# A change to a kernel

A Trainium2 kernel in raw Bass. Each change is traced through the code before it is run; then its result is given, and at the end why.

## The inputs

From the reference program:

~~~python
kernel_name = 'mk_adj_resnorm_d2_adj_r2_6af5ce'
_drawn_inputs = setup_inputs
def setup_inputs(seed: int=0):
    np.random.seed(seed)
    _w = jnp.asarray
    def _rec_inputs():
        import jax
        import jax.numpy as jnp
        _gk = jax.random.key(seed)
        x = -0.000929 + 1 * jax.random.normal(jax.random.fold_in(_gk, 1), (8, 2048, 64), jnp.float32)
        _a = jax.random.bernoulli(jax.random.fold_in(_gk, 2), 0.00390625, (8, 2048, 2048))
        _a = jnp.logical_or(_a, jnp.swapaxes(_a, -1, -2))
        _a = jnp.logical_or(_a, jnp.eye(2048, dtype=bool))
        _af = _a.astype(jnp.float32)
        _af = _af * jax.random.uniform(jax.random.fold_in(_gk, 3), (8, 2048, 2048), jnp.float32, 0.05, 1)
        adj = _af
        return (x, adj)
    x, adj = _rec_inputs()
    def _L0_gnn_setup():
        import jax, jax.numpy as jnp
        import numpy as np
        B, N, C, R = (4, 2048, 64, 16)
        EPS = 1e-12
        key = jax.random.key(seed)
        k_x, k_w, k_u = jax.random.split(key, 3)
        x = jax.random.normal(k_x, (B, N, C), dtype=jnp.float32)
        W = jax.random.uniform(k_w, (B, N, N), dtype=jnp.float32)
        U = 0.01 * jax.random.normal(k_u, (N, R), dtype=jnp.float32)
        w_scale = jnp.asarray(1.0, dtype=jnp.float32)
        return {'x': x, 'W': W, 'U': U, 'w_scale': w_scale}
    _L0_gnn_all = _L0_gnn_setup()
    _L0_gnn_in = {k: v for k, v in _L0_gnn_all.items() if k in ('U', 'w_scale')}
    del _L0_gnn_all
    def _L1_gnn_setup():
        import jax, jax.numpy as jnp
        import numpy as np
        B, N, F_IN, F_OUT = (128, 256, 64, 64)
        key = jax.random.key(seed)
        k1, k2, k3, k4 = jax.random.split(key, 4)
        stdv = 1.0 / np.sqrt(F_OUT)
        inp = jax.random.normal(k1, (B, N, F_IN), dtype=jnp.float32)
        adj = jax.random.uniform(k2, (B, N, N), dtype=jnp.float32)
        weight = jax.random.uniform(k3, (F_IN, F_OUT), minval=-stdv, maxval=stdv, dtype=jnp.float32)
        bias = jax.random.uniform(k4, (F_OUT,), minval=-stdv, maxval=stdv, dtype=jnp.float32)
        return {'input': inp, 'adj': adj, 'weight': weight, 'bias': bias}
    _L1_gnn_all = _L1_gnn_setup()
    _L1_gnn_in = {k: v for k, v in _L1_gnn_all.items() if k in ('weight', 'bias')}
    del _L1_gnn_all
    return {'x': x, 'adj': adj, 'L0_gnn_U': _L0_gnn_in['U'], 'L0_gnn_w_scale': _L0_gnn_in['w_scale'], 'L1_gnn_weight': _L1_gnn_in['weight'], 'L1_gnn_bias': _L1_gnn_in['bias']}
def setup_inputs(seed=0):
    import zlib
    import numpy as np
    out = dict(_drawn_inputs(seed))
    spreads = {}
    factors = {'L0_gnn_U': 64.0}
    for name, (base, spread) in spreads.items():
        noise = np.random.default_rng([zlib.crc32(name.encode()), seed]).standard_normal(out[name].shape)
        drawn = base * np.exp(spread * noise) if base else spread * noise
        out[name] = jnp.asarray(drawn.astype(out[name].dtype))
    for name, factor in factors.items():
        out[name] = (out[name] * factor).astype(out[name].dtype)
    return out
~~~

## The kernel

This version passes the check below.

~~~python
from contextlib import ExitStack
import concourse.bass as bass
from concourse import mybir
F32 = mybir.dt.float32
BF16 = mybir.dt.bfloat16
ALU = mybir.AluOpType
ACT = mybir.ActivationFunctionType
AX_X = mybir.AxisListType.X
P = 128
CHUNK = 4
CW = CHUNK * P
DEG_EPS = 1e-12
LN_EPS = 1e-5
LEFT_PARTS = (0, 0, 0, 1, 1, 1, 2, 2)
RIGHT_PARTS = (0, 1, 2, 0, 1, 2, 0, 1)
EARLY = 4
IN_MIX = 4
LEAD = 3
BEHIND = (0, 3, 0, 1, 1, 0, 0, 1, 0, 1, 0, 1, 0, 1, 1, 0, 0, 1, 1, 0, 1, 0, 1, 0, 1, 1, 0, 1, 0, 0, 1, 1, 0, 1, 0, 1, 1, 0, 1, 0)
NEXT_BY = (1, 2, 2)
STORE_AT = 2
BY_ONES = 2
CLEAR_AT = 1
LATE_ROOT = 6
ROOT_AT = 2
GATES = 4
PRODUCT_AT = 3
TURN_OUT_AT = 6
DEG_STEPS = 4
N0_STEPS = 11
N1_STEPS = 8
def build_chunks(T):
    return [(j, g, list(range(CHUNK * g, min(CHUNK * g + CHUNK, j + 1)))) for j in range(T) for g in range(j // CHUNK + 1)]
def mix_steps(T):
    out = []
    for g in range(T // CHUNK):
        blocks = range(CHUNK * g, CHUNK * g + CHUNK)
        rows = [(i, [j for j in blocks if j <= i], [j for j in blocks if j > i]) for i in range(T)]
        rows.sort(key=lambda r: 0 if not r[2] else 1 if not r[1] else 2)
        out.append(rows)
    return out
def window_plan(T, chunks):
    n = IN_MIX + LEAD
    plan = [("piece", IN_MIX), ("piece", IN_MIX + 1), ("turn", 0)] + [("piece", k) for k in range(IN_MIX + 2, n)]
    for c in range(len(chunks)):
        plan.append(("chunk", c))
        for _ in range(BEHIND[c]):
            plan.append(("piece", n))
            n += 1
    return plan, n
def graph_layers(nc, x, adj, u, w_scale, weight, bias, out):
    B, N, C = x.shape
    R = u.shape[1]
    T = N // P
    G = T // CHUNK
    chunks = build_chunks(T)
    NCH = len(chunks)
    mix = mix_steps(T)
    turned = [(g, i, tr) for g in range(G) for i, _, tr in mix[g] if tr]
    NTU = len(turned)
    first_turned = [min(n for n, step in enumerate(turned) if step[0] == g) for g in range(G)]
    spread_order = list(range(EARLY, T)) + list(range(EARLY))
    pieces = [(m, h) for m in spread_order for h in range(G // 2)]
    NP = len(pieces)
    ONES_FROM = T - BY_ONES
    SUMMED = sum(1 for j, g, _ in chunks if 0 < j < ONES_FROM and CHUNK * g < j)
    first_of_row = {}
    for c, (j, _, _) in enumerate(chunks):
        first_of_row.setdefault(j, c)
    adj_rows = adj.rearrange("b (r p) n -> b r p n", p=P)
    x_tiles = x.rearrange("b (t p) c -> b p t c", p=P)
    out_tiles = out.rearrange("b (t p) c -> b p t c", p=P)
    def place(row, par):
        return row if row >= EARLY or par == 0 else T + row
    def loads(row, b, t, n):
        again = row // CHUNK + 1
        return 16 * ((1 + again) * (b if row >= EARLY else t) + (1 if n == 1 else 1 + again))
    with ExitStack() as ctx:
        def sb(name, shape, dt=F32):
            return ctx.enter_context(nc.sbuf_tensor(name, shape, dt))
        def pb(name, shape, dt=F32):
            return ctx.enter_context(nc.psum_tensor(name, shape, dt))
        def sem(name):
            return ctx.enter_context(nc.semaphore(name))
        rows = sb("rows", [P, T + EARLY, N])
        xs = sb("xs", [P, 2, T, C])
        shared = sb("shared", [P, N])
        z = shared[:, 0:T * C].rearrange("p (t c) -> p t c", c=C)
        u_left = sb("u_left", [P, N], BF16)
        u_right = sb("u_right", [P, N], BF16)
        kt_last = sb("kt_last", [P, CW])
        kt = [shared[:, T * C:T * C + CW], shared[:, T * C + CW:T * C + 2 * CW], kt_last[:, :]]
        gate = sb("gate", [P, GATES, CW])
        yt = gate[:, 2:4]
        ut = sb("ut", [P, G // 2, CW])
        sums = sb("sums", [P, CW])
        square = sb("square", [P, T, C])
        part_a = square[:, CHUNK:2 * CHUNK]
        part_b = square[:, 2 * CHUNK:3 * CHUNK]
        ident = sb("ident", [P, P])
        ident_b = sb("ident_b", [P, P], BF16)
        ones = sb("ones", [P, 32])
        weight2 = sb("weight2", [P, P])
        bias_b = sb("bias_b", [P, 1, C])
        scale_b = sb("scale_b", [P, 1])
        row_sums = sb("row_sums", [P, T, G])
        row_sum = sb("row_sum", [P, T])
        deg = sb("deg", [P, T])
        deg_root = sb("deg_root", [P, T])
        d = sb("d", [P, T])
        d_out = sb("d_out", [P, T])
        n0_mean = sb("n0_mean", [P, CHUNK])
        n0_var = sb("n0_var", [P, 2, CHUNK])
        n0_root = sb("n0_root", [P, 2, CHUNK])
        n0_inv = sb("n0_inv", [P, CHUNK])
        n1_mean = sb("n1_mean", [P, T])
        n1_var = sb("n1_var", [P, T])
        n1_root = sb("n1_root", [P, T])
        n1_inv = sb("n1_inv", [P, T])
        one = sb("one", [P, 2])
        zero = sb("zero", [P, 1])
        ps_a = pb("ps_a", [P, 2, CW])
        ps_t = pb("ps_t", [P, 2, CW])
        ps_o = pb("ps_o", [P, 2, CW])
        ps_c = pb("ps_c", [P, CW])
        ps_v = pb("ps_v", [P, CW])
        u_in = rows[:, T + 2, 0:T * R].rearrange("p (t r) -> p t r", r=R)
        u_rest = rows[:, T + 2, 512:512 + T * R].rearrange("p (t r) -> p t r", r=R)
        u_rest2 = rows[:, T + 2, 1024:1024 + T * R].rearrange("p (t r) -> p t r", r=R)
        u_part = rows[:, T + 2, 1536:1536 + 3 * T * R // 2].bitcast(BF16).rearrange("p (s t r) -> p s t r", s=3, r=R)
        u_stack = rows[:, T + 3, :].bitcast(BF16).rearrange("p (e t s r) -> p e t s r", e=2, t=T, r=R)
        adj_in = [sem(f"adj_in{r}") for r in range(T + EARLY)]
        x_in = [sem("x_in0"), sem("x_in1")]
        u_in_done = sem("u_in_done")
        const_in = sem("const_in")
        ident_0 = sem("ident_0")
        ident_1 = sem("ident_1")
        weight_zero = sem("weight_zero")
        const_set = sem("const_set")
        u_split = sem("u_split")
        left_stacked = sem("left_stacked")
        u_turned = sem("u_turned")
        u_ready = sem("u_ready")
        gate_ready = sem("gate_ready")
        gate_done = sem("gate_done")
        flip_ready = sem("flip_ready")
        sum_done = sem("sum_done")
        acc_step = sem("acc_step")
        sums_zero = sem("sums_zero")
        k_done = sem("k_done")
        col_ready = sem("col_ready")
        col_out = sem("col_out")
        col_turned = sem("col_turned")
        deg_step = sem("deg_step")
        root_done = sem("root_done")
        z_ready = sem("z_ready")
        scale_done = sem("scale_done")
        kt_ready = sem("kt_ready")
        kt_done = sem("kt_done")
        kt_used = sem("kt_used")
        y_ready = sem("y_ready")
        y_out = sem("y_out")
        y_turned = sem("y_turned")
        n0_step = sem("n0_step")
        n0_rooted = sem("n0_rooted")
        x1_ready = sem("x1_ready")
        row_used = sem("row_used")
        u_out = sem("u_out")
        half_spread = sem("half_spread")
        o_ready = sem("o_ready")
        o_out = sem("o_out")
        f_ready = sem("f_ready")
        n1_step = sem("n1_step")
        n1_rooted = sem("n1_rooted")
        n1_read = sem("n1_read")
        out_ready = sem("out_ready")
        stored = sem("stored")
        def by_node(a):
            return a.rearrange("q (p t) -> q p t", t=T)
        def by_tile(ps):
            return ps[:, :, :].rearrange("p b n -> p (b n)").bitcast(BF16).rearrange("q (t p) -> q p t", t=T)
        block = ctx.enter_context(nc.Block())
        @block.sync
        def _(sp):
            def load_row(b, t, par, row):
                sp.dma_start(rows[:, place(row, par), :], adj_rows[b, row]).then_inc(adj_in[place(row, par)], 16)
            def store(b, par):
                sp.wait_ge(out_ready, b + 1)
                sp.dma_start(out_tiles[b], xs[:, par]).then_inc(stored, 16)
            def behind_the_mix(b, t, par, spread_before=True, last=False):
                if not last:
                    if spread_before:
                        sp.wait_ge(row_used, T * b)
                    else:
                        sp.wait_ge(u_ready, 2)
                    for row in range(EARLY):
                        load_row(b + 1, t + par, 1 - par, row)
                n = 0
                for g in range(G):
                    if g == STORE_AT and spread_before:
                        store(b - 1, 1 - par)
                    for h in range(g):
                        sp.wait_ge(kt_ready, NTU * b + first_turned[g] + CHUNK * (h + 1))
                        for row in range(CHUNK * g, CHUNK * g + CHUNK):
                            load_again(b, par, row, CHUNK * h, CHUNK * (h + 1))
                        while g == G - 1 and not last and n < NEXT_BY[h]:
                            load_next(b, t, par, n)
                            n += 1
                    sp.wait_ge(y_ready, G * b + g + 1)
                    for row in range(CHUNK * g, CHUNK * g + CHUNK):
                        load_again(b, par, row, CHUNK * g, row + 1)
            def load_again(b, par, row, lo, hi):
                sp.dma_start(rows[:, place(row, par), lo * P:hi * P], adj_rows[b, row][:, lo * P:hi * P]).then_inc(
                    adj_in[place(row, par)], 16)
            def load_next(b, t, par, n):
                sp.wait_ge(row_used, T * b + n + 1)
                load_row(b + 1, t + par, 1 - par, spread_order[n])
            def behind_the_spread(b, t, par, spread_before=True):
                for n in range(NEXT_BY[-1], T - EARLY):
                    load_next(b, t, par, n)
                if spread_before:
                    sp.wait_ge(stored, 16 * b)
                sp.dma_start(xs[:, 1 - par], x_tiles[b + 1]).then_inc(x_in[1 - par], 16)
            sp.dma_start(u_in, u.rearrange("(p t) r -> p t r", p=P)).then_inc(u_in_done, 16)
            for row in range(T):
                load_row(0, 0, 0, row)
            sp.dma_start(xs[:, 0], x_tiles[0]).then_inc(x_in[0], 16)
            behind_the_mix(0, 0, 0, spread_before=False)
            behind_the_spread(0, 0, 0, spread_before=False)
            with sp.Fori(0, B // 2 - 1) as t:
                behind_the_mix(2 * t + 1, t, 1)
                behind_the_spread(2 * t + 1, t, 1)
                behind_the_mix(2 * t + 2, t + 1, 0)
                behind_the_spread(2 * t + 2, t + 1, 0)
            behind_the_mix(B - 1, B // 2 - 1, 1, last=True)
            for h in range(G // 2):
                tiles = slice(h * T // 2, (h + 1) * T // 2)
                sp.wait_ge(out_ready, B + h)
                sp.dma_start(out_tiles[B - 1][:, tiles], xs[:, 0, tiles]).then_inc(stored, 16)
            sp.wait_ge(stored, 16 * (B + 1))
        @block.gpsimd
        def _(pool):
            pool.memset(ident[:, :], 0.0).then_inc(ident_0, 1)
            pool.wait_ge(ident_0, 1)
            pool.affine_select(out=ident[:, :], in_=ident[:, :], compare_op=ALU.not_equal, fill=1.0, base=0,
                               pattern=[[-1, P]], channel_multiplier=1).then_inc(ident_1, 1)
            def column_sums(b, par):
                base = SUMMED * b
                pool.wait_ge(sums_zero, b + 1)
                n = 0
                for c, (j, g, blocks) in enumerate(chunks):
                    w = P * len([i for i in blocks if i < j])
                    if j >= ONES_FROM or not w:
                        continue
                    pool.wait_ge(k_done, NCH * b + c + 1)
                    if n:
                        pool.wait_ge(acc_step, base + n)
                    acc = shared[:, g * CW:g * CW + w]
                    pool.tensor_tensor(acc, acc, rows[:, place(j, par), g * CW:g * CW + w], ALU.add).then_inc(acc_step, 1)
                    n += 1
            column_sums(0, 0)
            column_sums(1, 1)
            with pool.Fori(0, B // 2 - 1) as t:
                column_sums(2 * t + 2, 0)
                column_sums(2 * t + 3, 1)
        @block.tensor
        def _(pe):
            def build_chunk(b, t, par, c):
                j, g, blocks = chunks[c]
                w = P * len(blocks)
                buf = c % 2
                if c < 2:
                    if not (isinstance(b, int) and b == 0):
                        pe.wait_ge(y_out, G * b)
                else:
                    pe.wait_ge(gate_done, NCH * b + c - 1)
                pe.matmul(ps_a[:, buf, 0:w], u_left[:, j * P:(j + 1) * P], u_right[:, g * CW:g * CW + w],
                          start=True, stop=True).then_inc(gate_ready, 1)
                if first_of_row[j] == c:
                    pe.wait_ge(adj_in[place(j, par)], loads(j, b, t, 1))
                if c >= 2:
                    pe.wait_ge(sum_done, NCH * b + c - 1)
                for k, i in enumerate(blocks):
                    last = pe.transpose(ps_t[:, buf, k * P:(k + 1) * P],
                                        rows[:, place(i, par), j * P:(j + 1) * P], ident[:, :])
                last.then_inc(flip_ready, 1)
            def column_sums(b, par, j):
                if j == ONES_FROM:
                    pe.wait_ge(acc_step, SUMMED * (b + 1))
                    for g in range(G):
                        pe.matmul(ps_c[32 * g:32 * g + 32, :], ones[:, :], shared[:, g * CW:(g + 1) * CW],
                                  start=True, stop=False, skip_group_check=True)
                for g in range(G):
                    w = min(CW, (j - CHUNK * g) * P)
                    pe.wait_ge(k_done, NCH * b + first_of_row[j] + g + 1)
                    last = pe.matmul(ps_c[32 * g:32 * g + 32, 0:w], ones[:, :],
                                     rows[:, place(j, par), g * CW:g * CW + w],
                                     start=False, stop=(j == T - 1), skip_group_check=True)
                if j == T - 1:
                    last.then_inc(col_ready, 1)
            def turn_sums(b):
                pe.wait_ge(col_out, b + 1)
                if not (isinstance(b, int) and b == 0):
                    pe.wait_ge(n0_step, N0_STEPS * G * b)
                for k in range(CHUNK):
                    last = pe.transpose(ps_v[:, k * P:(k + 1) * P], sums[:, k * P:(k + 1) * P], ident[:, :])
                last.then_inc(col_turned, 1)
            def turn_k(b, par, n):
                g, i, tr = turned[n]
                if n < 2:
                    pe.wait_ge(k_done, NCH * b + NCH)
                else:
                    pe.wait_ge(kt_done, NTU * b + n - 1)
                for j in tr:
                    k = j - CHUNK * g
                    last = pe.transpose(ps_t[:, n % 2, k * P:(k + 1) * P],
                                        rows[:, place(j, par), i * P:(i + 1) * P], ident[:, :])
                last.then_inc(kt_ready, 1)
            def mix_batch(b, t, par, spread_before):
                n, half = 0, 0
                for g in range(G):
                    if g >= 2:
                        pe.wait_ge(y_out, G * b + g - 1)
                    started = [False, False]
                    for s, (i, nat, tr) in enumerate(mix[g]):
                        if g == 0:
                            pe.wait_ge(z_ready, G * b + i // CHUNK + 1)
                        parts = []
                        if tr:
                            lo = tr[0] - CHUNK * g
                            if n + 2 < NTU:
                                turn_k(b, par, n + 2)
                            parts.append((lo, len(tr), kt[n % 3][:, lo * P:(lo + len(tr)) * P], n))
                            n += 1
                        if nat:
                            lo = nat[0] - CHUNK * g
                            parts.append((lo, len(nat), rows[:, place(i, par), nat[0] * P:(nat[-1] + 1) * P], None))
                        for lo, k, moving, item in parts:
                            if item is not None:
                                pe.wait_ge(kt_done, NTU * b + item + 1)
                            assert started[half] or k == CHUNK
                            last = pe.matmul(ps_a[C * half:C * half + C, g % 2, lo * P:(lo + k) * P], z[:, i], moving,
                                             start=not started[half], stop=True, skip_group_check=True)
                            started[half] = True
                            half = 1 - half
                            if item is not None:
                                last.then_inc(kt_used, 1)
                        if s == 1 and g >= 1:
                            turn_y(b, g - 1)
                        if g == G - 1 and 2 <= s < IN_MIX + 2:
                            piece(b, t, par, s - 2)
                        if g == 0 and spread_before and s in (PRODUCT_AT, TURN_OUT_AT):
                            for h in range(G // 2):
                                (times_weight if s == PRODUCT_AT else turn_out)(b - 1, h)
                    last.then_inc(y_ready, 1)
            def turn_y(b, g):
                pe.wait_ge(y_out, G * b + g + 1)
                if g == 0:
                    pe.wait_ge(scale_done, b + 1)
                else:
                    pe.wait_ge(n0_step, N0_STEPS * (G * b + g))
                for k in range(CHUNK):
                    last = pe.transpose(ps_v[:, k * P:(k + 1) * P], yt[:, g % 2, k * P:(k + 1) * P], ident[:, :])
                last.then_inc(y_turned, 1)
            def piece(b, t, par, n):
                m, h = pieces[n]
                if n == 0 and not (isinstance(b, int) and b == 0):
                    pe.wait_ge(n1_read, 2 * b)
                if h == 0 or (isinstance(b, int) and b == B - 1):
                    pe.wait_ge(x1_ready, G * b + m // CHUNK + 1)
                    pe.wait_ge(adj_in[place(m, par)], loads(m, b, t, 2))
                for q in range(2):
                    g = 2 * h + q
                    last = pe.matmul(ps_o[C * q:C * q + C, h, :], xs[:, par, m, :],
                                     rows[:, place(m, par), g * CW:(g + 1) * CW],
                                     start=(m == spread_order[0]), stop=(m == spread_order[-1]), skip_group_check=True)
                if isinstance(b, int) and b == B - 1 and m == spread_order[-1]:
                    last.then_inc(half_spread, 1)
                elif h == G // 2 - 1:
                    last.then_inc(row_used, 1)
            def times_weight(b, h):
                pe.wait_ge(u_out, 2 * b + h + 1)
                pe.wait_ge(const_in, 64)
                pe.matmul(ps_o[:, h, :], weight2[:, :], ut[:, h, :], start=True, stop=True,
                          skip_group_check=True).then_inc(o_ready, 1)
            def turn_out(b, h):
                pe.wait_ge(o_out, 2 * b + h + 1)
                for k in range(CHUNK):
                    last = pe.transpose(ps_o[:, h, k * P:(k + 1) * P], ut[:, h, k * P:(k + 1) * P], ident[:, :])
                last.then_inc(f_ready, 1)
            plan, planned = window_plan(T, chunks)
            def window(b, t, par):
                for what, n in plan:
                    if what == "piece":
                        piece(b, t, par, n)
                    elif what == "turn":
                        turn_y(b, G - 1)
                    else:
                        build_chunk(b + 1, t + par, 1 - par, n)
                close_build(b + 1, 1 - par)
                for n in range(planned, NP):
                    piece(b, t, par, n)
            def close_build(b, par):
                for j in range(ONES_FROM, T):
                    column_sums(b, par, j)
                turn_k(b, par, 0)
                turn_k(b, par, 1)
                turn_sums(b)
            pe.wait_ge(const_set, 5)
            pe.wait_ge(left_stacked, 3)
            for e, ps in enumerate((ps_a, ps_t)):
                target = ps[:, :, :].rearrange("p b n -> p (b n)").bitcast(BF16)
                if e == 1:
                    pe.wait_ge(u_split, 5 + 3)
                for tt in range(T):
                    last = pe.transpose(target[:, tt * P:(tt + 1) * P],
                                        u_stack[:, e, tt].rearrange("p s r -> p (s r)"), ident_b[:, :])
                last.then_inc(u_turned, 1)
            pe.wait_ge(u_ready, 2)
            pe.wait_ge(ident_1, 1)
            for c in range(NCH):
                build_chunk(0, 0, 0, c)
            close_build(0, 0)
            mix_batch(0, 0, 0, False)
            window(0, 0, 0)
            with pe.Fori(0, B // 2 - 1) as t:
                mix_batch(2 * t + 1, t, 1, True)
                window(2 * t + 1, t, 1)
                mix_batch(2 * t + 2, t + 1, 0, True)
                window(2 * t + 2, t + 1, 0)
            mix_batch(B - 1, B // 2 - 1, 1, True)
            for h in range(G // 2):
                for k, n in enumerate(range(IN_MIX + h, NP, 2)):
                    piece(B - 1, B // 2 - 1, 1, n)
                    if k == 1 and h == 0:
                        turn_y(B - 1, G - 1)
                    if k == 1 and h == 1:
                        times_weight(B - 1, 0)
                    if k == 3 and h == 1:
                        turn_out(B - 1, 0)
            times_weight(B - 1, 1)
            turn_out(B - 1, 1)
        @block.scalar
        def _(act):
            def gates(b, spread):
                for c, (j, g, blocks) in enumerate(chunks):
                    w = P * len(blocks)
                    act.wait_ge(gate_ready, NCH * b + c + 1)
                    if c >= GATES:
                        act.wait_ge(k_done, NCH * b + c + 1 - GATES)
                    elif c == 2 and spread:
                        act.wait_ge(y_turned, G * b)
                    act.activation(gate[:, c % GATES, 0:w], ps_a[:, c % 2, 0:w], ACT.Sigmoid).then_inc(gate_done, 1)
                    if c == CLEAR_AT and spread:
                        clear_sums()
                    if c == ROOT_AT and spread:
                        root_n0(b - 1, G - 1)
            def degrees(b):
                act.activation(one[:, 1:2], one[:, 0:1], ACT.Sqrt)
                act.wait_ge(col_ready, b + 1)
                act.copy(sums[:, :], ps_c[:, :]).then_inc(col_out, 1)
                act.wait_ge(deg_step, DEG_STEPS * b + 3)
                act.activation(deg_root[:, :], deg[:, :], ACT.Sqrt).then_inc(root_done, 1)
            def spread_out(b):
                act.wait_ge(row_used, T * b + T)
                for h in range(G // 2):
                    act.copy(ut[:, h, :], ps_o[:, h, :]).then_inc(u_out, 1)
            def root_n0(b, g):
                act.wait_ge(n0_step, N0_STEPS * (G * b + g) + 10)
                act.activation(n0_root[:, g % 2, :], n0_var[:, g % 2, :], ACT.Sqrt).then_inc(n0_rooted, 1)
            def leave_out(b, h):
                act.wait_ge(o_ready, 2 * b + h + 1)
                act.copy(ut[:, h, :], ps_o[:, h, :]).then_inc(o_out, 1)
            def root_n1(run, tiles):
                act.wait_ge(n1_step, N1_STEPS * run + 7)
                act.activation(n1_root[:, tiles], n1_var[:, tiles], ACT.Sqrt).then_inc(n1_rooted, 1)
            def mix_batch(b, spread_before):
                def turn(n):
                    g, i, tr = turned[n]
                    lo, w = (tr[0] - CHUNK * g) * P, len(tr) * P
                    act.wait_ge(kt_ready, NTU * b + n + 1)
                    if n >= 3:
                        act.wait_ge(kt_used, NTU * b + n - 2)
                    act.copy(kt[n % 3][:, lo:lo + w], ps_t[:, n % 2, lo:lo + w]).then_inc(kt_done, 1)
                def leave(g):
                    act.wait_ge(y_ready, G * b + g + 1)
                    act.copy(yt[:, g % 2, :], ps_a[:, g % 2, :]).then_inc(y_out, 1)
                for n in range(NTU):
                    turn(n)
                    if n == 1 and spread_before:
                        for h in range(G // 2):
                            leave_out(b - 1, h)
                    for g in range(1, G):
                        if n == first_turned[g] + 1:
                            leave(g - 1)
                    if n == first_turned[1] + 5:
                        if spread_before:
                            root_n1(b - 1, slice(0, T))
                        root_n0(b, 0)
                    if n == first_turned[2] + 8:
                        root_n0(b, 1)
                    if n == first_turned[3] + LATE_ROOT:
                        root_n0(b, 2)
                leave(G - 1)
            def clear_sums():
                act.copy(shared[:, :], zero[:, :].to_broadcast([P, N])).then_inc(sums_zero, 1)
            def build(b, spread=True):
                gates(b, spread)
                degrees(b)
            act.wait_ge(weight_zero, 1)
            for q in range(2):
                half = slice(C * q, C * q + C)
                act.dma_start(weight2[half, half], weight).then_inc(const_in, 16)
            act.dma_start(bias_b[:, 0, :], bias.partition_broadcast(P)).then_inc(const_in, 16)
            act.dma_start(scale_b[:, :], w_scale.partition_broadcast(P)).then_inc(const_in, 16)
            act.wait_ge(u_split, 5)
            for part in range(3):
                slots = [s for s in range(len(LEFT_PARTS)) if LEFT_PARTS[s] == part]
                act.copy(u_stack[:, 0, :, slots[0]:slots[-1] + 1, :],
                         u_part[:, part].unsqueeze(2).to_broadcast([P, T, len(slots), R])).then_inc(left_stacked, 1)
            act.wait_ge(u_turned, 1)
            act.copy(by_node(u_left[:, :]), by_tile(ps_a)).then_inc(u_ready, 1)
            act.wait_ge(const_set, 5)
            clear_sums()
            build(0, spread=False)
            mix_batch(0, False)
            build(1)
            spread_out(0)
            with act.Fori(0, B // 2 - 1) as t:
                mix_batch(2 * t + 1, True)
                build(2 * t + 2)
                spread_out(2 * t + 1)
                mix_batch(2 * t + 2, True)
                build(2 * t + 3)
                spread_out(2 * t + 2)
            mix_batch(B - 1, True)
            root_n0(B - 1, G - 1)
            for h in range(G // 2):
                act.wait_ge(half_spread, h + 1)
                act.copy(ut[:, h, :], ps_o[:, h, :]).then_inc(u_out, 1)
                leave_out(B - 1, h)
                root_n1(B - 1 + h, slice(h * T // 2, (h + 1) * T // 2))
        @block.vector
        def _(dve):
            def build(b, par, spread=True):
                def add(c):
                    j, g, blocks = chunks[c]
                    w = P * len(blocks)
                    k = rows[:, place(j, par), g * CW:g * CW + w]
                    dve.wait_ge(flip_ready, NCH * b + c + 1)
                    dve.tensor_tensor(k, k, ps_t[:, c % 2, 0:w], ALU.add).then_inc(sum_done, 1)
                def multiply(c):
                    j, g, blocks = chunks[c]
                    w = P * len(blocks)
                    k = rows[:, place(j, par), g * CW:g * CW + w]
                    dve.wait_ge(gate_done, NCH * b + c + 1)
                    dve.wait_ge(sum_done, NCH * b + c + 1)
                    dve.scalar_tensor_tensor(k, k, 1.0, gate[:, c % GATES, 0:w], ALU.mult, ALU.mult,
                                             accum_out=row_sums[:, j, g:g + 1]).then_inc(k_done, 1)
                for c in range(NCH):
                    if c == 0:
                        add(c)
                    if c + 1 < NCH:
                        add(c + 1)
                    multiply(c)
                    if c == ROOT_AT and spread:
                        norm0_b(b - 1, 1 - par, G - 1)
            def degrees(b, t, par):
                base = DEG_STEPS * b
                dve.wait_ge(k_done, NCH * b + NCH)
                dve.tensor_reduce(row_sum[:, :], row_sums[:, :, :], AX_X, ALU.add).then_inc(deg_step, 1)
                dve.wait_ge(deg_step, base + 1)
                dve.wait_ge(col_turned, b + 1)
                col = ps_v[:, :].rearrange("p (k g r) -> p g k r", k=CHUNK, r=32)[:, :, :, 0]
                dve.tensor_tensor(deg[:, :].rearrange("p (g k) -> p g k", k=CHUNK),
                                  row_sum[:, :].rearrange("p (g k) -> p g k", k=CHUNK), col, ALU.add).then_inc(deg_step, 1)
                dve.wait_ge(deg_step, base + 2)
                dve.tensor_scalar(deg[:, :], deg[:, :], 0.5, DEG_EPS, ALU.mult, ALU.max).then_inc(deg_step, 1)
                dve.wait_ge(root_done, b + 1)
                dve.reciprocal(d[:, :], deg_root[:, :]).then_inc(deg_step, 1)
                dve.wait_ge(deg_step, base + 4)
                dve.wait_ge(x_in[par], 16 * t + 16)
                for g in range(G):
                    s = slice(CHUNK * g, CHUNK * g + CHUNK)
                    dve.tensor_tensor(z[:, s, :], xs[:, par, s, :],
                                      d[:, s].unsqueeze(2).to_broadcast([P, CHUNK, C]), ALU.mult).then_inc(z_ready, 1)
                dve.wait_ge(const_in, 64)
                dve.tensor_scalar(d_out[:, :], d[:, :], scale_b[:, 0:1], 0.5, ALU.mult, ALU.mult).then_inc(scale_done, 1)
                dve.wait_ge(scale_done, b + 1)
            def norm0_a(b, par, g):
                base = N0_STEPS * (G * b + g)
                step = [0]
                def link(ins):
                    step[0] += 1
                    ins.then_inc(n0_step, 1)
                    dve.wait_ge(n0_step, base + step[0])
                s = slice(CHUNK * g, CHUNK * g + CHUNK)
                xv = xs[:, par, s, :]
                y = ps_v[:, :].rearrange("p (k h c) -> p k h c", k=CHUNK, h=2)
                dv = d_out[:, s].unsqueeze(2).to_broadcast([P, CHUNK, C])
                sq = square[:, 0:CHUNK]
                dve.wait_ge(y_turned, G * b + g + 1)
                link(dve.tensor_tensor(part_a, y[:, :, 0, :], dv, ALU.mult))
                link(dve.tensor_tensor(part_b, y[:, :, 1, :], dv, ALU.mult))
                link(dve.tensor_tensor(part_a, part_a, part_b, ALU.add))
                link(dve.tensor_tensor(xv, xv, part_a, ALU.add))
                link(dve.tensor_reduce(n0_mean[:, :], xv, AX_X, ALU.add))
                link(dve.tensor_scalar(n0_mean[:, :], n0_mean[:, :], 1.0 / C, None, ALU.mult))
                link(dve.tensor_tensor(xv, xv, n0_mean[:, :].unsqueeze(2).to_broadcast([P, CHUNK, C]), ALU.subtract))
                link(dve.tensor_tensor(sq, xv, xv, ALU.mult))
                link(dve.tensor_reduce(n0_var[:, g % 2, :], sq, AX_X, ALU.add))
                link(dve.tensor_scalar(n0_var[:, g % 2, :], n0_var[:, g % 2, :], 1.0 / C, LN_EPS, ALU.mult, ALU.add))
            def norm0_b(b, par, g):
                s = slice(CHUNK * g, CHUNK * g + CHUNK)
                xv = xs[:, par, s, :]
                dve.wait_ge(n0_rooted, G * b + g + 1)
                dve.reciprocal(n0_inv[:, :], n0_root[:, g % 2, :]).then_inc(n0_step, 1)
                dve.wait_ge(n0_step, N0_STEPS * (G * b + g + 1))
                dve.tensor_tensor(xv, xv, n0_inv[:, :].unsqueeze(2).to_broadcast([P, CHUNK, C]),
                                  ALU.mult).then_inc(x1_ready, 1)
                dve.wait_ge(x1_ready, G * b + g + 1)
            def norm1_first(b, par, h, to):
                dve.wait_ge(f_ready, 2 * b + h + 1)
                x1, s = [xs[:, v, h * T // 2:(h + 1) * T // 2, :].rearrange("p (q k) c -> p k q c", k=CHUNK)
                         for v in (par, to)]
                f = ps_o[:, h, :].rearrange("p (k q c) -> p k q c", k=CHUNK, c=C)
                dve.tensor_tensor(s, x1, f, ALU.add).then_inc(n1_read, 1)
                dve.wait_ge(n1_read, 2 * b + h + 1)
            def norm1_a(run, par, tiles):
                step = [0]
                size = tiles.stop - tiles.start
                def link(ins):
                    step[0] += 1
                    ins.then_inc(n1_step, 1)
                    dve.wait_ge(n1_step, N1_STEPS * run + step[0])
                xv = xs[:, par, tiles]
                mean, var, sq = n1_mean[:, tiles], n1_var[:, tiles], square[:, tiles]
                link(dve.tensor_tensor(xv, xv, bias_b[:, :, :].to_broadcast([P, size, C]), ALU.add))
                link(dve.tensor_reduce(mean, xv, AX_X, ALU.add))
                link(dve.tensor_scalar(mean, mean, 1.0 / C, None, ALU.mult))
                link(dve.tensor_tensor(xv, xv, mean.unsqueeze(2).to_broadcast([P, size, C]), ALU.subtract))
                link(dve.tensor_tensor(sq, xv, xv, ALU.mult))
                link(dve.tensor_reduce(var, sq, AX_X, ALU.add))
                link(dve.tensor_scalar(var, var, 1.0 / C, LN_EPS, ALU.mult, ALU.add))
            def norm1_b(run, par, tiles):
                size = tiles.stop - tiles.start
                xv = xs[:, par, tiles]
                dve.wait_ge(n1_rooted, run + 1)
                dve.reciprocal(n1_inv[:, tiles], n1_root[:, tiles]).then_inc(n1_step, 1)
                dve.wait_ge(n1_step, N1_STEPS * (run + 1))
                dve.tensor_tensor(xv, xv, n1_inv[:, tiles].unsqueeze(2).to_broadcast([P, size, C]),
                                  ALU.mult).then_inc(out_ready, 1)
            def mix_batch(b, par, spread_before):
                if spread_before:
                    for h in range(G // 2):
                        norm1_first(b - 1, 1 - par, h, 1 - par)
                    norm1_a(b - 1, 1 - par, slice(0, T))
                for g in range(G):
                    norm0_a(b, par, g)
                    if g == 0 and spread_before:
                        norm1_b(b - 1, 1 - par, slice(0, T))
                    if g < G - 1:
                        norm0_b(b, par, g)
            dve.memset(weight2[:, :], 0.0).then_inc(weight_zero, 1)
            dve.memset(ones[:, :], 1.0).then_inc(const_set, 1)
            dve.memset(row_sums[:, :, :], 0.0).then_inc(const_set, 1)
            dve.memset(zero[:, :], 0.0).then_inc(const_set, 1)
            dve.memset(one[:, 0:1], 1.0).then_inc(const_set, 1)
            dve.wait_ge(ident_1, 1)
            dve.tensor_copy(ident_b[:, :], ident[:, :]).then_inc(const_set, 1)
            dve.wait_ge(const_set, 5)
            split = [0]
            def link(ins):
                split[0] += 1
                ins.then_inc(u_split, 1)
                dve.wait_ge(u_split, split[0])
            dve.wait_ge(u_in_done, 16)
            link(dve.tensor_copy(u_part[:, 0], u_in))
            link(dve.tensor_tensor(u_rest, u_in, u_part[:, 0], ALU.subtract))
            link(dve.tensor_copy(u_part[:, 1], u_rest))
            link(dve.tensor_tensor(u_rest2, u_rest, u_part[:, 1], ALU.subtract))
            link(dve.tensor_copy(u_part[:, 2], u_rest2))
            for lo in range(0, len(RIGHT_PARTS), 3):
                hi = min(lo + 3, len(RIGHT_PARTS))
                link(dve.tensor_copy(u_stack[:, 1, :, lo:hi, :],
                                     u_part[:, 0:hi - lo].rearrange("p s t r -> p t s r")))
            dve.wait_ge(u_turned, 2)
            dve.tensor_copy(by_node(u_right[:, :]), by_tile(ps_t)).then_inc(u_ready, 1)
            dve.wait_ge(u_ready, 2)
            build(0, 0, spread=False)
            degrees(0, 0, 0)
            mix_batch(0, 0, False)
            build(1, 1)
            degrees(1, 0, 1)
            with dve.Fori(0, B // 2 - 1) as t:
                mix_batch(2 * t + 1, 1, True)
                build(2 * t + 2, 0)
                degrees(2 * t + 2, t + 1, 0)
                mix_batch(2 * t + 2, 0, True)
                build(2 * t + 3, 1)
                degrees(2 * t + 3, t + 1, 1)
            mix_batch(B - 1, 1, True)
            norm0_b(B - 1, 1, G - 1)
            dve.wait_ge(stored, 16 * (B - 1))
            for h in range(G // 2):
                tiles = slice(h * T // 2, (h + 1) * T // 2)
                norm1_first(B - 1, 1, h, 0)
                norm1_a(B - 1 + h, 0, tiles)
                norm1_b(B - 1 + h, 0, tiles)
_INS = ["x", "adj", "L0_gnn_U", "L0_gnn_w_scale", "L1_gnn_weight", "L1_gnn_bias"]
def kernel(**inputs):
    import numpy as _np
    import concourse.bacc as _bacc
    from concourse import mybir as _mybir
    from concourse.bass_utils import run_bass_kernel_spmd as _run
    nc = _bacc.Bacc("TRN2", target_bir_lowering=False, num_devices=1)
    arrays, args = {}, []
    for name in _INS:
        a = _np.ascontiguousarray(inputs[name])
        if a.ndim == 0:
            a = a.reshape(1)
        arrays[f"in_{name}"] = a
        args.append(nc.dram_tensor(f"in_{name}", a.shape, _mybir.dt.from_np(a.dtype), kind="ExternalInput").ap())
    out = nc.dram_tensor("out", inputs["x"].shape, F32, kind="ExternalOutput").ap()
    graph_layers(nc, *args, out)
    r = _run(nc, [arrays], core_ids=[0])
    return r.results[0]["out"]
~~~

## The check

Each version is built for the chip and then run in the instruction-level simulator with its race detector on. The run must end, and the outputs must be finite and agree with the reference within bounds. A version can fail by a data race, a semaphore race, a deadlock, NaN or inf, wrong values, a read of memory that it has not written, or a refusal by the build. The simulator fills memory that was never written with NaN and refuses most reads of bytes that still belong to an earlier tile. The race detector takes semaphore waits and drains, with what follows from them, as order. Queue order serves between TensorE's matmuls and transposes, except in the row-tile case below; on another engine it does not order a compute instruction's write after an earlier compute instruction's read, whatever the distance. It also counts as data races, when nothing orders them, two engines on one PSUM bank and 32-partition quadrant, reads included; two matmuls from different row tiles of one tiling mode into one bank and quadrant; and two Pool instructions in which different Q7 cores both read or both write the same 16 partitions, the cores being counted from each operand's start partition. A wait on an engine's compute instruction covers its earlier compute instructions. Most reads of SBUF or PSUM bytes last written under another tensor's name are refused, padding included.

## Change 1, to the kernel above

~~~diff
--- before.py
+++ after.py
@@ -24,6 +24,8 @@
 LATE_ROOT = 6
 ROOT_AT = 2
 GATES = 4
+LATER_GATES = 8
+LOADS_BEFORE_ROOT = 4
 PRODUCT_AT = 3
 TURN_OUT_AT = 6
 DEG_STEPS = 4
@@ -86,11 +88,14 @@
         xs = sb("xs", [P, 2, T, C])
         shared = sb("shared", [P, N])
         z = shared[:, 0:T * C].rearrange("p (t c) -> p t c", c=C)
-        u_left = sb("u_left", [P, N], BF16)
-        u_right = sb("u_right", [P, N], BF16)
+        later = sb("later", [P, LATER_GATES - GATES, CW])
+        u_left = later[:, 0:2].rearrange("p b n -> p (b n)").bitcast(BF16)
+        u_right = later[:, 2:4].rearrange("p b n -> p (b n)").bitcast(BF16)
         kt_last = sb("kt_last", [P, CW])
         kt = [shared[:, T * C:T * C + CW], shared[:, T * C + CW:T * C + 2 * CW], kt_last[:, :]]
         gate = sb("gate", [P, GATES, CW])
+        gate_of = [gate[:, k, :] if k < GATES else later[:, k - GATES, :] for k in range(LATER_GATES)]
+        gates_kept = nc.dram_tensor("gates_kept", [NCH, P, CW], F32, kind="Internal").ap()
         yt = gate[:, 2:4]
         ut = sb("ut", [P, G // 2, CW])
         sums = sb("sums", [P, CW])
@@ -143,6 +148,8 @@
         u_ready = sem("u_ready")
         gate_ready = sem("gate_ready")
         gate_done = sem("gate_done")
+        gate_saved = [sem(f"gate_saved{k}") for k in range(GATES)]
+        gate_in = [sem(f"gate_in{k}") for k in range(LATER_GATES)]
         flip_ready = sem("flip_ready")
         sum_done = sem("sum_done")
         acc_step = sem("acc_step")
@@ -225,6 +232,10 @@
             for row in range(T):
                 load_row(0, 0, 0, row)
             sp.dma_start(xs[:, 0], x_tiles[0]).then_inc(x_in[0], 16)
+            for c, (j, g, blocks) in enumerate(chunks):
+                w = P * len(blocks)
+                sp.wait_ge(gate_done, c + 1)
+                sp.dma_start(gates_kept[c][:, 0:w], gate[:, c % GATES, 0:w]).then_inc(gate_saved[c % GATES], 16)
             behind_the_mix(0, 0, 0, spread_before=False)
             behind_the_spread(0, 0, 0, spread_before=False)
             with sp.Fori(0, B // 2 - 1) as t:
@@ -269,13 +280,11 @@
                 j, g, blocks = chunks[c]
                 w = P * len(blocks)
                 buf = c % 2
-                if c < 2:
-                    if not (isinstance(b, int) and b == 0):
-                        pe.wait_ge(y_out, G * b)
-                else:
-                    pe.wait_ge(gate_done, NCH * b + c - 1)
-                pe.matmul(ps_a[:, buf, 0:w], u_left[:, j * P:(j + 1) * P], u_right[:, g * CW:g * CW + w],
-                          start=True, stop=True).then_inc(gate_ready, 1)
+                if isinstance(b, int) and b == 0:
+                    if c >= 2:
+                        pe.wait_ge(gate_done, c - 1)
+                    pe.matmul(ps_a[:, buf, 0:w], u_left[:, j * P:(j + 1) * P], u_right[:, g * CW:g * CW + w],
+                              start=True, stop=True).then_inc(gate_ready, 1)
                 if first_of_row[j] == c:
                     pe.wait_ge(adj_in[place(j, par)], loads(j, b, t, 1))
                 if c >= 2:
@@ -442,18 +451,25 @@
             turn_out(B - 1, 1)
         @block.scalar
         def _(act):
-            def gates(b, spread):
+            def make_gates():
                 for c, (j, g, blocks) in enumerate(chunks):
                     w = P * len(blocks)
-                    act.wait_ge(gate_ready, NCH * b + c + 1)
+                    act.wait_ge(gate_ready, c + 1)
                     if c >= GATES:
-                        act.wait_ge(k_done, NCH * b + c + 1 - GATES)
-                    elif c == 2 and spread:
+                        act.wait_ge(k_done, c + 1 - GATES)
+                        act.wait_ge(gate_saved[c % GATES], 16 * (c // GATES))
+                    act.activation(gate[:, c % GATES, 0:w], ps_a[:, c % 2, 0:w], ACT.Sigmoid).then_inc(gate_done, 1)
+            def load_gates(b):
+                for c, (j, g, blocks) in enumerate(chunks):
+                    w, k = P * len(blocks), c % LATER_GATES
+                    if c >= LATER_GATES:
+                        act.wait_ge(k_done, NCH * b + c + 1 - LATER_GATES)
+                    elif c == 2:
                         act.wait_ge(y_turned, G * b)
-                    act.activation(gate[:, c % GATES, 0:w], ps_a[:, c % 2, 0:w], ACT.Sigmoid).then_inc(gate_done, 1)
-                    if c == CLEAR_AT and spread:
+                    act.dma_start(gate_of[k][:, 0:w], gates_kept[c][:, 0:w]).then_inc(gate_in[k], 16)
+                    if c == CLEAR_AT:
                         clear_sums()
-                    if c == ROOT_AT and spread:
+                    if c == LOADS_BEFORE_ROOT - 1:
                         root_n0(b - 1, G - 1)
             def degrees(b):
                 act.activation(one[:, 1:2], one[:, 0:1], ACT.Sqrt)
@@ -504,8 +520,8 @@
                 leave(G - 1)
             def clear_sums():
                 act.copy(shared[:, :], zero[:, :].to_broadcast([P, N])).then_inc(sums_zero, 1)
-            def build(b, spread=True):
-                gates(b, spread)
+            def build(b):
+                load_gates(b)
                 degrees(b)
             act.wait_ge(weight_zero, 1)
             for q in range(2):
@@ -522,7 +538,10 @@
             act.copy(by_node(u_left[:, :]), by_tile(ps_a)).then_inc(u_ready, 1)
             act.wait_ge(const_set, 5)
             clear_sums()
-            build(0, spread=False)
+            make_gates()
+            degrees(0)
+            for k in range(GATES):
+                act.wait_ge(gate_saved[k], 16 * (NCH // GATES))
             mix_batch(0, False)
             build(1)
             spread_out(0)
@@ -553,9 +572,14 @@
                     j, g, blocks = chunks[c]
                     w = P * len(blocks)
                     k = rows[:, place(j, par), g * CW:g * CW + w]
-                    dve.wait_ge(gate_done, NCH * b + c + 1)
+                    if spread:
+                        n = c % LATER_GATES
+                        dve.wait_ge(gate_in[n], 16 * (NCH // LATER_GATES) * (b - 1) + 16 * (c // LATER_GATES + 1))
+                    else:
+                        n = c % GATES
+                        dve.wait_ge(gate_done, c + 1)
                     dve.wait_ge(sum_done, NCH * b + c + 1)
-                    dve.scalar_tensor_tensor(k, k, 1.0, gate[:, c % GATES, 0:w], ALU.mult, ALU.mult,
+                    dve.scalar_tensor_tensor(k, k, 1.0, gate_of[n][:, 0:w], ALU.mult, ALU.mult,
                                              accum_out=row_sums[:, j, g:g + 1]).then_inc(k_done, 1)
                 for c in range(NCH):
                     if c == 0:
~~~

### Trace

1. The diff, hunk by hunk.
 - Constants `LATER_GATES = 8`, `LOADS_BEFORE_ROOT = 4`.
 - Buffers: `u_left`/`u_right` become bf16 views of a new tensor `later` [P,4,512]. `gate_of` names 8 slots. DRAM `gates_kept` is [40,P,512].
 - Semaphores: `gate_saved` ×4, `gate_in` ×8.
 - SP: 40 stores of gates after the first loads.
 - PE: the gate matmul, with its `gate_done` wait, only for b=0; its `y_out` wait is gone.
 - ACT: `make_gates` for batch 0, `load_gates` by DMA later. `build` loses `spread`. Four `gate_saved` waits stand before `mix_batch(0)`.
 - DVE: `multiply` waits `gate_in` or `gate_done` and reads `gate_of[n]`.

2. Shapes and space. T=16, G=4, NCH=4(1+2+3+4)=40, so 40//4=10 and 40//8=5 exactly. `later` takes 4·512·4=8192 bytes, and the two removed tensors took 2·4096: no growth. `later[:, 0:2]` flattened is 1024 fp32, or 2048 bf16, which `by_node` and the matmul slices need. All of these accesses carry the name `later`. Semaphores come to about 90 of 256.

3. Do gates repeat over batches? The matmul took `u_left` and `u_right` alone, with no b in either operand, so `gates_kept[c]` holds the right value for every batch. Store and load both use columns 0:w of the same chunk, so no unwritten DRAM is read.

4. Saving in batch 0. SP waits `gate_done >= c+1` and stores `gate[:, c % 4]`. ACT at c=4 waits `k_done >= 1` and `gate_saved[0] >= 16`; at c=39 it waits `k_done >= 36` and `gate_saved[3] >= 144`. The ninth store of slot 3 (c=35) makes that 144. Each slot has one store in flight, because its next activation waits for the previous store, so the increments of two DMAs never mix. After `degrees(0)` all four are awaited at 160 = 16·10, covering every store before `yt` (gate slots 2,3) is written and before DRAM is read back.

5. Can SP's stores block progress? All 16 row loads and `xs` are issued ahead of them. Batch 0 needs nothing from `behind_the_mix` before its mix. PE waits `gate_done >= c-1`, ACT needs stores four chunks back, and DVE needs the gate and `sum_done`. No edge returns to a later SP item. The early loads of batch 1 over the U scratch still wait `u_ready >= 2`.

6. PE waits removed for b≥1. Chunks 0 and 1 transpose into `ps_t`, which ACT read for `kt`; the old guard was `y_out >= G*b`. `plan` puts `("turn", 0)` ahead of chunk 0, and `turn_y(b, 3)` waits `y_out >= 4b+4`, which for the build of b+1 is the same number. It comes after every kt copy on ACT. From c=2 on, `sum_done >= 40b+c-1` means add(c-2) has read its bank. The `ps_t` accesses stay ordered.

7. Was `gate_done` also protecting `ps_a`? The next mix writes bank 0 for g=0 and bank 1 for g=1. The last readers are leave(2) and leave(3), both covered by the same `y_out` wait. In batch 0 the last readers are activations 38 and 39; `close_build` waits `k_done >= 40`, and multiply 39 waited `gate_done >= 40`. Closed.

8. `clear_sums` lost the `gate_ready` wait ahead of it. In `load_gates(b)` nothing is awaited at c=0 or c=1, then ACT overwrites all of `shared`, so does a matmul of the old mix still read `z` or kt? ACT's immediately preceding work is `leave(3)`, with `act.wait_ge(y_ready, G*(b-1)+4)`. That increment sits on the last mix matmul, and the Trainium skill's TensorE page says matmuls complete in program order. DVE's z writes reach it through `z_ready`, and Pool's sums through `acc_step`, PE and `col_ready`. Ordered.

9. Load slots at the start of a build, b=1. Slots 0,1 go unguarded; their last readers were multiplies 36 and 37 and stores 36 and 37. ACT has passed `deg_step >= 3`, which DVE reached only after `k_done >= 40`, and the `gate_saved` waits. Slots 2,3 hold `yt`: `elif c == 2` waits `y_turned >= 4b`, the last turn of the old batch. Slots 4..7 overwrite the U views: PE's last reader is matmul 39, and `make_gates` waited `gate_ready >= 40`, to which both `u_ready` writes lead. For b=2 and later the old slot readers are covered by `degrees(b-1)`.

10. Inside a build. At c=8 ACT waits `k_done >= 40b+1`: multiply 0 has finished with slot 0. At c=39 it waits 40b+32: chunk 31, slot 7. DVE waits `gate_in[n]` at 80(b-1)+16(c//8+1). For b=1, c=0 this is 16; for b=1, c=39 it is 80; for b=2, c=0 it is 96; for b=7, c=39 it is 560. Each slot gets exactly five loads per build. A next load is issued only after the multiply that waited for the last one, so the DMA page's warning about two DMAs in flight on one semaphore does not apply. Every wait is for the full multiple of 16.

11. Deadlock in the later builds. ACT issues loads 0..3, then `root_n0(b-1, 3)`, which needs `n0_step` from DVE's finished `norm0_a`. That needs `turn_y(b-1,3)`, which PE issues before chunk 0. DVE does multiplies 0..2, needing loads 0..2, then `norm0_b`, needing the root; ACT needs no multiply of this build before the root. ACT's first `k_done` wait is at c=8. PE's chunk 3 waits for add(1) only. Piece 16, the first with m=12, needs `x1_ready` of group 3 and lies well after chunk 3 in the plan. No cycle.

12. Reuse by `yt` in the following mix. `leave(0)` writes gate slot 2. DVE awaited all loads, `k_done` reached 40b+40, and ACT saw that through `deg_step`. The two `sums` accesses still have `col_out` and `col_ready` between them. Operands are SBUF fp32 for DVE and plain non-casting DMAs from ACT and SP, both legal.

13. Weighing. Counts divide exactly, and the removed `y_out` wait has an equal one on the same path. The riskiest new access is the unguarded `clear_sums` over `z` and kt, closed by `act.wait_ge(y_ready, G * b + g + 1)` in `leave(G - 1)`; next is the load over the U views, closed by `gate_ready >= 40`. The forecast is that the version passes.

Verdict before the run: it passes the check (chance of passing: 91 in 100).

### Result

The version passed the check. It also gave the right result on a Trainium2 chip.

## Why change 1 passed

A near version failed with a data race:

~~~text
RaceCondition: Single-core race (core 0)
WRITE(gate) without proper synchronization with prior op READ(gate) that updates gate_saved2 to 160, but this WRITE only waited on gate_saved2 >= 144. The prior op is SDMA packets on HWDGE queue of SP (qSPDynamicHW) engines 0,1,2,3,4,5,6,7,8,9,10,11,12,13,14,15 (#56 on engine 0).
Prior Instruction I-147 :  SP DMACopy wait:S[gate_done]>=39 out=[dt.float32@gates_kept_set+2490368:[[512, 128], [1, 512]]] in=[dt.float32@gate_set+1024:[[2048, 128], [1, 512]]] queue=qSPDynamicHW mode=Copy oob_is_err=True cce_op=AluOpType.bypass single_packet=False ant_dge_precooked=True  update:S[gate_saved2]+=16
[cut]
~~~

From that version to this one:

~~~diff
--- before.py
+++ after.py
@@ -461,7 +461,4 @@
                     act.activation(gate[:, c % GATES, 0:w], ps_a[:, c % 2, 0:w], ACT.Sigmoid).then_inc(gate_done, 1)
             def load_gates(b):
-                if isinstance(b, int) and b == 1:
-                    for k in range(GATES):
-                        act.wait_ge(gate_saved[k], 16 * (NCH // GATES))
                 for c, (j, g, blocks) in enumerate(chunks):
                     w, k = P * len(blocks), c % LATER_GATES
@@ -544,4 +541,6 @@
             make_gates()
             degrees(0)
+            for k in range(GATES):
+                act.wait_ge(gate_saved[k], 16 * (NCH // GATES))
             mix_batch(0, False)
             build(1)
~~~

The easiest place to break was the second use of the `gate` tensor: `yt = gate[:, 2:4]`. In `mix_batch(0, False)`, `leave(0)` copies into gate slot 2, from which SP's store of chunk 38 may still be reading. `make_gates` waits for stores only when it reuses a slot. At c=38 that is `gate_saved[2]` at 16·9 = 144, which covers chunk 34, while the tenth store raises it to 160. `gate_done` and `k_done` say nothing about SP's read.

Here `act.wait_ge(gate_saved[k], 16 * (NCH // GATES))`, value 160, stands between `degrees(0)` and `mix_batch(0, False)`. In the near version the same waits stood in `load_gates` for b == 1, after that mix. Its message fits: I-147 waits `gate_done` >= 39, reads at element 1024 (slot 2) and writes at 2490368 = 38·128·512, and the WRITE(gate) had waited only for 144. The message does not name the writer; it is likely `leave(0)`.

The deciding rule comes from the message, and the Trainium skill's DMA page agrees: only the full semaphore count shows that a DMA is finished.

The trace in hindsight. Step 4 decided it: it awaited all four counters at 160 before `yt` is written and before DRAM is read back, which is the fault of the near version.

Step 2 is false in "about 90 of 256": the printed kernel takes 78 semaphores with the 12 new ones. Step 11 is false in "PE's chunk 3 waits for add(1) only": chunk 3 is the first of row 3, so it also waits `adj_in[place(3, par)]`. That row load is issued by `behind_the_mix` and needs no chunk of this build, so no cycle follows.

The pass settles, for the check, the doubts over `clear_sums`, the overwritten U views and the removed `y_out` waits. The chip run gave the right result.

To carry over. When a DMA is added that reads a buffer which another name aliases, check that its full completion count is awaited before the first write through the alias, as well as before the next reuse of the same slot.
